# A change to a kernel

A Trainium2 kernel in Tile for eight cores. Each change is traced through the code before it is run; then its result is given, and at the end why.

## The reference

~~~python
import numpy as np
import jax
import jax.numpy as jnp
def _softmax(x, axis=-1):
    return jax.nn.softmax(x, axis=axis)
def _gelu(x):
    return jax.nn.gelu(x, approximate=True)
def _silu(x):
    return jax.nn.silu(x)
def _sigmoid(x):
    return jax.nn.sigmoid(x)
def _layernorm(x, axis=-1, eps=1e-05):
    m = jnp.mean(x, axis=axis, keepdims=True)
    v = jnp.var(x, axis=axis, keepdims=True)
    return (x - m) / jnp.sqrt(v + eps)
def _scatter_add(tgt, idx, src, axis=0):
    return tgt.at[idx].add(src)
def _segment_sum(src, seg, n):
    return jax.ops.segment_sum(src, seg, n)
kernel_name = 'mk_cond_resid_d2_seqx_r2_10ffca'
def setup_float32(seed: int=0):
    np.random.seed(seed)
    _w = jnp.asarray
    def _rec_inputs():
        import jax
        import jax.numpy as jnp
        _rk = jax.random.key(0)
        x = -7.109e-05 + 0.9999 * jax.random.normal(jax.random.fold_in(_rk, 1), (8, 1024, 512), jnp.float32)
        _lenS = 1024 - jax.random.randint(jax.random.fold_in(_rk, 7), (8,), 0, max(1, 1024 // 4) + 1, jnp.int32)
        _lenS2 = 1024 - jax.random.randint(jax.random.fold_in(_rk, 8), (8,), 0, max(1, 1024 // 4) + 1, jnp.int32)
        cond_1024 = -0.00356592 + 0.997978 * jax.random.normal(jax.random.fold_in(_rk, 11), (8, 512), jnp.float32)
        return (x, cond_1024)
    x, cond_1024 = _rec_inputs()
    def _L0_cond_setup():
        import jax, jax.numpy as jnp
        import numpy as np
        import math
        N, T, D, H = (128, 256, 512, 512)
        key = jax.random.key(0)
        k1, k2, k3, k4 = jax.random.split(key, 4)
        x = jax.random.normal(k1, (N, T, D), dtype=jnp.float32)
        h0 = jax.random.normal(k2, (N, H), dtype=jnp.float32)
        Wx = jax.random.normal(k3, (D, H), dtype=jnp.float32) / math.sqrt(D)
        Wh = jax.random.normal(k4, (H, H), dtype=jnp.float32) / math.sqrt(H)
        b = jnp.zeros((H,), dtype=jnp.float32)
        return {'x': x, 'h0': h0, 'Wx': Wx, 'Wh': Wh, 'b': b}
    _L0_cond_all = _L0_cond_setup()
    _L0_cond_in = {k: v for k, v in _L0_cond_all.items() if k in ('Wx', 'Wh', 'b')}
    del _L0_cond_all
    def _L1_cond_setup():
        import jax, jax.numpy as jnp
        import numpy as np
        N, T, D, H = (128, 256, 512, 512)
        key = jax.random.key(0)
        k1, k2, k3, k4 = jax.random.split(key, 4)
        x = jax.random.normal(k1, (N, T, D), dtype=jnp.float32)
        h0 = jax.random.normal(k2, (N, H), dtype=jnp.float32)
        Wx = jax.random.normal(k3, (D, H), dtype=jnp.float32) / np.sqrt(D)
        Wh = jax.random.normal(k4, (H, H), dtype=jnp.float32) / np.sqrt(H)
        b = jnp.zeros((H,), dtype=jnp.float32)
        return {'x': x, 'h0': h0, 'Wx': Wx, 'Wh': Wh, 'b': b}
    _L1_cond_all = _L1_cond_setup()
    _L1_cond_in = {k: v for k, v in _L1_cond_all.items() if k in ('Wx', 'Wh', 'b')}
    del _L1_cond_all
    return {'x': x, 'cond_1024': cond_1024, 'L0_cond_Wx': _L0_cond_in['Wx'], 'L0_cond_Wh': _L0_cond_in['Wh'], 'L0_cond_b': _L0_cond_in['b'], 'L1_cond_Wx': _L1_cond_in['Wx'], 'L1_cond_Wh': _L1_cond_in['Wh'], 'L1_cond_b': _L1_cond_in['b']}
def reference_float32(x, cond_1024, L0_cond_Wx, L0_cond_Wh, L0_cond_b, L1_cond_Wx, L1_cond_Wh, L1_cond_b):
    import jax
    import jax.numpy as jnp
    def _L0_cond_ref(x, h0, Wx, Wh, b):
        import jax, jax.numpy as jnp
        import numpy as np
        import math
        N, T, D, H = (128, 256, 512, 512)
        xW = jnp.einsum('ntd,dh->nth', x, Wx) + b
        def step(h_prev, xw_t):
            h_next = jnp.tanh(h_prev @ Wh + xw_t)
            return (h_next, h_next)
        _, hs = jax.lax.scan(step, h0, jnp.swapaxes(xW, 0, 1))
        return jnp.swapaxes(hs, 0, 1)
    def _L1_cond_ref(x, h0, Wx, Wh, b):
        import jax, jax.numpy as jnp
        import numpy as np
        N, T, D, H = (128, 256, 512, 512)
        xW = jnp.einsum('ntd,dh->tnh', x, Wx) + b
        def step(h, xw_t):
            h_next = jnp.tanh(h @ Wh + xw_t)
            return (h_next, h_next)
        _, hs = jax.lax.scan(step, h0, xW)
        return jnp.swapaxes(hs, 0, 1)
    x = x + _L0_cond_ref(x, cond_1024, L0_cond_Wx, L0_cond_Wh, L0_cond_b)
    x = x + _L1_cond_ref(x, cond_1024, L1_cond_Wx, L1_cond_Wh, L1_cond_b)
    return x
_drawn_inputs = setup_float32
def setup_float32(seed=0):
    import zlib
    import numpy as np
    out = dict(_drawn_inputs(seed))
    spreads = {'L0_cond_b': (0.0, 0.1), 'L1_cond_b': (0.0, 0.1)}
    factors = {}
    for name, (base, spread) in spreads.items():
        noise = np.random.default_rng([zlib.crc32(name.encode()), seed]).standard_normal(out[name].shape)
        drawn = base * np.exp(spread * noise) if base else spread * noise
        out[name] = jnp.asarray(drawn.astype(out[name].dtype))
    for name, factor in factors.items():
        out[name] = (out[name] * factor).astype(out[name].dtype)
    return out
def setup_inputs():
    return {k: jnp.asarray(v).astype(jnp.bfloat16) for k, v in setup_float32(0).items()}
def reference(**inputs):
    out = reference_float32(**{k: v.astype(jnp.float32) for k, v in inputs.items()})
    return jax.tree.map(lambda v: v.astype(jnp.bfloat16), out)
~~~

## The kernel

This version passes the check below.

~~~python
import concourse.bass as bass
import concourse.tile as tile
from concourse import mybir
from concourse.libnrt import PhysicalAddress, get_dma_mask_from_physical, logical_to_physical_core_id
from concourse.masks import make_identity
BF = mybir.dt.bfloat16
F32 = mybir.dt.float32
AF = mybir.ActivationFunctionType
ALU = mybir.AluOpType
ET = mybir.EngineType
T = 1024
D = 512
K = 4
L = 22
C = (T + L - 1) // L
NP = L // 2
CL = T - (C - 1) * L
WARM = (14, 13)
WARMUPS = 6
MO = 66
TOL = D * 2.0 ** -16
W2 = WARM[1]
ORDER = list(range(W2, L)) + list(range(W2))
def input_shard_spec():
    return {
        "x": (("core_a", "core_b", "hbm"), None, None),
        "cond_1024": (("core_a", "core_b", "hbm"), None),
    }
def cols(j):
    return C if j < CL else C - 1
def kernel(tc, ins, outs):
    nc = tc.nc
    x = ins["x"][0]
    out = outs[0][:, :, :]
    import contextlib
    st = contextlib.ExitStack()
    with st:
        pool = st.enter_context(tc.sbuf_pool(name="sb", bufs=1))
        wpool = st.enter_context(tc.sbuf_pool(name="warm", bufs=2))
        ps_chain = st.enter_context(tc.psum_pool(name="psc", bufs=1))
        ps_xw = st.enter_context(tc.psum_pool(name="psx", bufs=2))
        ps_tr = st.enter_context(tc.psum_pool(name="pst", bufs=2))
        rows = pool.tile([2 * C, NP, D], BF, name="rows")
        xs = [rows[:, i] for i in range(NP)]
        rows1 = pool.tile([C, NP, D], BF, name="rows1")
        own = [(rows[0:C] if j % 2 == 0 else rows1[:])[:, j // 2] for j in range(L)]
        wx = [pool.tile([128, K, D], BF, name=f"wx{l}") for l in range(2)]
        wht = pool.tile([128, 2, K, D], BF, name="wh")
        wh = [wht[:, l] for l in range(2)]
        bT = [pool.tile([128, K], BF, name=f"b{l}") for l in range(2)]
        h0T = pool.tile([128, K], BF, name="h0T")
        def load_x(engs, i, m=1):
            n = cols(2 * i)
            for jj in range(2):
                src = bass.AP(x.tensor, x.offset + (2 * i + jj) * D, [[L * D, n], [2 * D, m], [1, D]])
                engs[jj].dma_start(out=rows[jj * C:jj * C + n, i:i + m], in_=src)
        def load_w(eng, t, name, ks=range(K)):
            src = ins[name].rearrange("(k p) h -> p k h", p=128)
            ks = list(ks)
            eng.dma_start(out=t[:, ks[0]:ks[-1] + 1], in_=src[:, ks[0]:ks[-1] + 1])
        seq = [L - WARM[0] + s for s in range(WARM[0])] + list(range(L - WARM[0]))
        pairs = []
        for j in seq:
            if j // 2 not in pairs:
                pairs.append(j // 2)
        warmer = pool.tile([128, 512], BF, name="warmer")
        ident = pool.tile([128, 128], BF, name="ident")
        ones = pool.tile([128, 128], BF, name="ones")
        nc.vector.memset(warmer[:], 0.0)
        for i in [p for p in pairs if cols(2 * p) < C]:
            nc.vector.memset(rows[:, i], 0.0)
        nc.vector.memset(ones[:], 1.0)
        make_identity(nc, ident[:])
        with tc.manual_schedule(engines={ET.SP, ET.Activation}):
            load_x([nc.sync, nc.scalar], pairs[0])
            load_w(nc.sync, wx[0], "L0_cond_Wx")
            load_x([nc.sync, nc.scalar], pairs[1])
            load_w(nc.scalar, wh[0], "L0_cond_Wh")
            for i, m in ((6, 1), (7, 1), (8, 3), (0, 4)):
                load_x([nc.sync, nc.sync], i, m)
            with nc.allow_non_contiguous_dma(reason="state and bias columns"):
                nc.sync.dma_start(out=h0T[:], in_=ins["cond_1024"][0].rearrange("(k p) -> p k", p=128))
                nc.sync.dma_start(out=bT[1][:], in_=ins["L1_cond_b"].rearrange("(k p) -> p k", p=128))
            load_w(nc.sync, wx[1], "L1_cond_Wx")
            load_w(nc.sync, wh[1], "L1_cond_Wh")
        with nc.allow_non_contiguous_dma(reason="bias columns"):
            nc.gpsimd.dma_start(out=bT[0][:], in_=ins["L0_cond_b"].rearrange("(k p) -> p k", p=128))
        xTt = pool.tile([128, NP, K, 2, C], BF, name="xT")
        xT = [xTt[:, i] for i in range(NP)]
        x2f = pool.tile([128, NP * K * 2 * C + MO], BF, name="x2T")
        nc.gpsimd.memset(x2f[:, NP * K * 2 * C:], 0.0)
        x2Tt = x2f[:, 0:NP * K * 2 * C].rearrange("p (i k j c) -> p i k j c", i=NP, k=K, j=2)
        x2T = [x2Tt[:, i] for i in range(NP)]
        xwt = pool.tile([128, 2, L, K, C], F32, name="xw")
        xw = [[xwt[:, l, j] for j in range(L)] for l in range(2)]
        hTt = pool.tile([128, 2, NP, K, 2, C], BF, name="hT")
        hT = [[hTt[:, l, i] for i in range(NP)] for l in range(2)]
        wend = [pool.tile([128, K, C - l], BF, name=f"wend{l}") for l in range(2)]
        okl = pool.tile([128, 2], F32, name="okl")
        ok_mine = pool.tile([128, 1], F32, name="ok_mine")
        ok_all = pool.tile([128, 8, 1], F32, name="ok_all")
        ok_i = pool.tile([128, 1], mybir.dt.int32, name="ok_i")
        big = pool.tile([2 * C, 7, NP, D], BF, name="big")
        chain = [[ps_chain.tile([128, K, 128], F32, name=f"ch{l}{q}")[:, :, 0:C] for q in range(2)] for l in range(2)]
        def busy(n):
            for _ in range(n):
                pw = ps_xw.tile([128, 512], F32, name="pw", tag="pxw")
                nc.tensor.matmul(pw[:], lhsT=warmer[:, :128], rhs=warmer[:], start=True, stop=True)
        pts = {}
        def transposes(i, half):
            if half == 0:
                pts[i] = ps_tr.tile([128, K, 2 * C], BF, name="ptr", tag="pt")
            pt = pts[i]
            for m in (2 * half, 2 * half + 1):
                nc.tensor.transpose(pt[:, m, :], xs[i][:, m * 128:(m + 1) * 128], ident[0:2 * C, 0:2 * C])
            if half == 1:
                nc.vector.tensor_copy(xT[i].rearrange("p k j c -> p k (j c)"), pt[:])
        def xw_unit(l, j, direct=None):
            src = (xT if l == 0 else x2T)[j // 2]
            p = ps_xw.tile([128, K, 128], F32, name="pxw", tag="pxw")
            for m in range(K):
                for k in range(K):
                    nc.tensor.matmul(p[:, m, 0:C], lhsT=wx[l][:, k, m * 128:(m + 1) * 128],
                                     rhs=src[:, k, j % 2], start=(k == 0), stop=(k == K - 1))
            if direct is not None:
                nc.vector.tensor_tensor(out=chain[l][direct % 2][:, :, 1:C], in0=p[:, :, 0:C - 1],
                                        in1=bT[l][:].unsqueeze(2).to_broadcast([128, K, C - 1]), op=ALU.add)
            nc.vector.tensor_tensor(out=xw[l][j], in0=p[:, :, 0:C],
                                    in1=bT[l][:].unsqueeze(2).to_broadcast([128, K, C]), op=ALU.add)
        def add_out(j):
            i, jj = j // 2, j % 2
            n = C - 1 if j >= W2 else C
            nc.vector.tensor_tensor(out=x2T[i][:, :, jj, 0:n], in0=x2T[i][:, :, jj, 0:n], in1=hT[1][i][:, :, jj, 0:n],
                                    op=ALU.add)
        def out_rows_unit(j):
            p = ps_tr.tile([128, D], BF, name="pout", tag="pt")
            for m in range(K):
                o = ((j // 2 * K + m) * 2 + j % 2) * C
                nc.tensor.transpose(p[0:MO, m * 128:(m + 1) * 128], x2f[:, o:o + MO], ident[:])
            return p[0:C]
        state = {}
        def place(l, s):
            if l == 0:
                return (L - WARM[0] + s, 0, C - 1) if s < WARM[0] else (s - WARM[0], 0, C)
            return (s, 0, C - 1) if s < L else (s - L, 1, C)
        def seed(l, s):
            j, a, b = place(l, s)
            lo = 1 if l == 0 and s < WARM[0] else 0
            nc.vector.tensor_copy(chain[l][s % 2][:, :, lo:lo + b - a], xw[l][j][:, :, a:b])
        def step(l, s):
            W = WARM[l]
            j, a, b = place(l, s)
            lo = 1 if l == 0 and s < W else 0
            hi = lo + b - a
            bank = chain[l][s % 2]
            if l == 0 and s < W - 1:
                dst = wpool.tile([128, K, C], BF, name="hw", tag="hw")[:, :, lo:hi]
            elif s == W - 1:
                dst = wend[l][:, :, lo:hi]
            else:
                dst = hT[l][j // 2][:, :, j % 2, a:b]
            if l == 0 and s == 0:
                nc.scalar.activation(dst, xw[0][j][:, :, a:b], AF.Tanh)
            else:
                if l == 1 and s == 0:
                    prev, n = h0T[:].unsqueeze(2), 1
                else:
                    prev, n = state[l], hi - lo
                for m in range(K):
                    for k in range(K):
                        nc.tensor.matmul(bank[:, m, lo:lo + n], lhsT=wh[l][:, k, m * 128:(m + 1) * 128],
                                         rhs=prev[:, k], start=False, stop=(k == K - 1), skip_group_check=True)
                nc.scalar.activation(dst, bank[:, :, lo:hi], AF.Tanh)
            if l == 0 and s == W - 1:
                dst = wend[0][:, :, 0:C]
            state[l] = dst
        dchk = [pool.tile([128, K, C - 1 - l], F32, name=f"d{l}") for l in range(2)]
        dsq = [pool.tile([128, K, C - 1 - l], BF, name=f"dd{l}") for l in range(2)]
        def check_diff(l):
            end = hT[0][NP - 1][:, :, 1, 0:C - 1] if l == 0 else hT[1][(W2 - 1) // 2][:, :, (W2 - 1) % 2, 1:C - 1]
            nc.vector.tensor_tensor(out=dchk[l][:], in0=end, in1=wend[l][:, :, 1:C - l], op=ALU.subtract)
        def check_square(l):
            nc.vector.tensor_tensor(out=dsq[l][:], in0=dchk[l][:], in1=dchk[l][:], op=ALU.mult)
        def check_sum(l):
            n = C - 1 - l
            p = ps_tr.tile([128, n], F32, name="pchk", tag="pt")
            for k in range(K):
                nc.tensor.matmul(p[:], lhsT=ones[:], rhs=dsq[l][:, k], start=(k == 0), stop=(k == K - 1))
            le = pool.tile([128, n], F32, name=f"le{l}")
            nc.vector.tensor_scalar(le[:], p[:], TOL, None, op0=ALU.is_le)
            nc.vector.tensor_reduce(out=okl[:, l:l + 1], in_=le[:], axis=mybir.AxisListType.X, op=ALU.min)
        def add_x2(j):
            i, jj = j // 2, j % 2
            nc.vector.tensor_tensor(out=x2T[i][:, :, jj], in0=xT[i][:, :, jj], in1=hT[0][i][:, :, jj], op=ALU.add)
        S1, S2 = WARM[0] + L, WARM[1] + L
        with tc.manual_schedule(engines={ET.PE, ET.Activation, ET.DVE}):
            busy(WARMUPS)
            transposes(pairs[0], 0)
            transposes(pairs[0], 1)
            for l in range(2):
                for q in range(2):
                    nc.tensor.matmul(chain[l][q], lhsT=warmer[:, :128], start=True, stop=True, skip_group_check=True,
                                     rhs=warmer[:, :K * C].rearrange("p (a b) -> p a b", a=K))
            busy(1)
            xw_unit(0, seq[0])
            step(0, 0)
            transposes(pairs[1], 0)
            transposes(pairs[1], 1)
            xw_unit(0, seq[1], direct=1)
            xw_unit(0, seq[2], direct=2)
            def outputs(t):
                if t > W2:
                    p = out_rows_unit(ORDER[t - 1 - W2])
                if t >= W2:
                    add_out(ORDER[t - W2])
                if t > W2:
                    nc.vector.tensor_copy(own[ORDER[t - 1 - W2]], p)
            for s in range(1, S1):
                j = s - WARM[0]
                step(0, s)
                if s == 1:
                    transposes(pairs[2], 0)
                    transposes(pairs[2], 1)
                if s + 2 < L:
                    xw_unit(0, seq[s + 2])
                if j >= 1:
                    xw_unit(1, j - 1)
                if j >= 0:
                    add_x2(j)
                if j >= 1:
                    seed(1, j - 1)
                if s + 2 < S1:
                    seed(0, s + 2)
                if s == 2:
                    transposes(pairs[3], 0)
                    transposes(pairs[3], 1)
                elif s > 2 and (s + 5) // 2 < NP:
                    transposes(pairs[(s + 5) // 2], 1 - s % 2)
                if s == 4:
                    nc.gpsimd.tensor_copy(wend[0][:, :, 0:1], h0T[:].unsqueeze(2))
                if j >= 2:
                    step(1, j - 2)
                    if j - 2 == W2:
                        nc.vector.tensor_copy(hT[1][(W2 - 1) // 2][:, :, (W2 - 1) % 2, 0:1], wend[1][:, :, 0:1])
                    outputs(j - 2)
            xw_unit(1, L - 1)
            for t in range(L - 2, S2):
                step(1, t)
                outputs(t)
                if t == L - 2:
                    seed(1, t + 1)
                if t + 2 < S2:
                    seed(1, t + 2)
                if t == L + 2:
                    check_diff(0)
                elif t == L + 3:
                    check_square(0)
                elif t == L + 4:
                    check_sum(0)
            p = out_rows_unit(ORDER[-1])
            nc.vector.tensor_copy(own[ORDER[-1]], p)
            check_diff(1)
            check_square(1)
            check_sum(1)
            nc.vector.tensor_tensor(out=ok_mine[:], in0=okl[:, 0:1], in1=okl[:, 1:2], op=ALU.min)
        def out_rows(j, r):
            return bass.AP(out.tensor, out.offset + (r[0] * T + j) * D, [[L * D, cols(j)], [T * D, len(r)], [1, D]])
        def out_own(i, m, jj):
            return bass.AP(out.tensor, out.offset + (2 * i + jj) * D, [[L * D, cols(2 * i)], [2 * D, m], [1, D]])
        with tc.collective(replica_groups=[list(range(8))], shared_outs=[big[:], ok_all[:]], sems=L + 1) as cc:
            for arm in tc.SwitchCoreId([ET.Pool, ET.SP], n=512):
                rank = arm.logical % 8
                if rank == 0:
                    cc.wait_entry_barrier(synchronizes=[big[:]])
                    inc = 0
                    for r in range(1, 8):
                        src = logical_to_physical_core_id(arm.logical + r, arm.node_id_4)
                        mask = get_dma_mask_from_physical(src, arm.pa.phys)
                        inc += bin(mask).count("1")
                    def send_own(i0, m, jj):
                        n = cols(2 * i0 + jj)
                        nc.sync.dma_start(out=out_own(i0, m, jj), in_=(rows1 if jj else rows)[0:n, i0:i0 + m])
                    groups = {3: (0, 2), 7: (2, 2), 11: (4, 2)}
                    for j in ORDER:
                        if j >= W2 - 1:
                            send_own(j // 2, 1, j % 2)
                        p0 = (j % 2) * C
                        src = big[p0:p0 + C, :, j // 2, :]
                        cc.wait_inc(cc.sems[j], inc, acquire=[src])
                        nc.sync.dma_start(out=out_rows(j, range(1, 8)), in_=src[0:cols(j)])
                        if j in groups:
                            for jj in range(2):
                                send_own(*groups[j], jj)
                else:
                    dst = logical_to_physical_core_id(arm.logical - rank, arm.node_id_4)
                    pa = PhysicalAddress.from_phys(dst, arm.node_id_4)
                    mask = get_dma_mask_from_physical(arm.pa.phys, dst)
                    for j in ORDER:
                        p0 = (j % 2) * C
                        cc.remote_dma(big[p0:p0 + C, rank - 1, j // 2, :], own[j], remote_sem=cc.sems[j], pid=pa.pnc,
                                      routing_id=pa.rid, dma_engine_mask=mask)
            inc = cc.remote_dma_broadcast_einops(ok_all[:], ok_mine[:], remote_sem=cc.sems[L], repeat="R p f -> S p R f")
            cc.wait_inc(cc.sems[L], inc, acquire=[ok_all[:]])
        okm = pool.tile([128, 1], F32, name="okm")
        nc.vector.tensor_reduce(out=okm[:], in_=ok_all[:, :, 0], axis=mybir.AxisListType.X, op=ALU.min)
        nc.vector.tensor_copy(ok_i[:], okm[:])
        ok = nc.values_load(ok_i[0:1, 0:1], min_val=0, max_val=1,
                            skip_runtime_bounds_check_because="an integer made from 0.0 or 1.0")
        with tc.If(ok == 0):
            hb = [pool.tile([128, K], BF, name=f"hb{n}") for n in range(2)]
            pre = pool.tile([128, K], F32, name="pre")
            seqx = pool.tile([128, K], F32, name="seqx")
            nc.vector.tensor_copy(x2Tt, xTt[:])
            with tc.For_i(0, 2, 1) as l:
                nc.vector.tensor_copy(hb[0][:], h0T[:])
                with tc.For_i(0, C, 1) as c:
                    with tc.For_i(0, NP, 1) as i:
                        for jj in range(2):
                            p = ps_tr.tile([128, K], F32, name="pseq", tag="pt")
                            for m in range(K):
                                for k in range(K):
                                    nc.tensor.matmul(p[:, m:m + 1], lhsT=wht[:, bass.ds(l, 1), k, m * 128:(m + 1) * 128].squeeze(1),
                                                     rhs=hb[jj][:, k:k + 1], start=(k == 0), stop=(k == K - 1))
                            nc.vector.tensor_copy(
                                seqx[:].unsqueeze(1),
                                xwt[:, bass.ds(l, 1), bass.ds(2 * i + jj, 1), :, bass.ds(c, 1)].squeeze(4).squeeze(1))
                            nc.vector.tensor_tensor(out=pre[:], in0=p[:], in1=seqx[:], op=ALU.add)
                            nc.scalar.activation(hb[1 - jj][:], pre[:], AF.Tanh)
                            nc.vector.tensor_copy(hTt[:, bass.ds(l, 1), bass.ds(i, 1), :, jj, bass.ds(c, 1)].squeeze(4).squeeze(1),
                                                  hb[1 - jj][:].unsqueeze(1))
                nc.vector.tensor_tensor(out=x2Tt, in0=x2Tt, in1=hTt[:, bass.ds(l, 1)].squeeze(1), op=ALU.add)
                with tc.For_i(0, NP, 1) as i:
                    p = ps_xw.tile([128, K, 128], F32, name="pxwf", tag="pxw")
                    for m in range(K):
                        for k in range(K):
                            nc.tensor.matmul(p[:, m, 0:2 * C], lhsT=wx[1][:, k, m * 128:(m + 1) * 128],
                                             rhs=x2Tt[:, bass.ds(i, 1), k].rearrange("p i j c -> p (i j c)"),
                                             start=(k == 0), stop=(k == K - 1))
                    nc.vector.tensor_tensor(
                        out=xwt[:, 1, bass.ds(2 * i, 2)].rearrange("p j k c -> p k j c"),
                        in0=p[:, :, 0:2 * C].rearrange("p k (j c) -> p k j c", j=2),
                        in1=bT[1][:].unsqueeze(2).unsqueeze(3).to_broadcast([128, K, 2, C]), op=ALU.add)
            with tc.For_i(0, NP, 1) as i:
                p = ps_tr.tile([128, D], BF, name="poutf", tag="pt")[0:2 * C]
                for m in range(K):
                    nc.tensor.transpose(p[:, m * 128:(m + 1) * 128],
                                        x2Tt[:, bass.ds(i, 1), m].rearrange("p i j c -> p (i j c)"), ident[:])
                nc.vector.tensor_copy(rows[:, bass.ds(i, 1)].squeeze(1), p)
            for i0, n in ((0, 4), (4, 4), (8, 3)):
                fb = big[:].rearrange("p r i d -> p (r i d)")[:, 0:8 * n * D].rearrange("p (r f) -> p r f", r=8)
                mine = rows[:, i0:i0 + n].rearrange("p i d -> p (i d)")
                with tc.collective(replica_groups=[list(range(8))], shared_outs=[fb], sems=1) as cf:
                    inc = cf.remote_dma_broadcast_einops(fb, mine, remote_sem=cf.sems[0], repeat="R p f -> S p R f")
                    cf.wait_inc(cf.sems[0], inc, acquire=[fb])
                for j in range(2 * i0, 2 * (i0 + n)):
                    p0 = (j % 2) * C
                    src = fb[p0:p0 + cols(j), :, (j // 2 - i0) * D:(j // 2 - i0 + 1) * D]
                    nc.gpsimd.dma_start(out=out_rows(j, range(8)), in_=src)
~~~

## The check

Each version is built for the chip and then run in the instruction-level simulator with its race detector on. The run must end, and the outputs must be finite and agree with the reference within bounds. A version can fail by a data race, a semaphore race, a deadlock, NaN or inf, wrong values, a read of memory that it has not written, or a refusal by the build. The simulator fills memory that was never written with NaN and refuses most reads of bytes that still belong to an earlier tile. Tile gives a tile its slot at its first write; tiles of one tag take their slots in the order in which the code first writes them, while other ready work may be reordered; a deadlock over slots is found when the kernel is built.

## Change 1, to the kernel above

~~~diff
--- before.py
+++ after.py
@@ -17,10 +17,10 @@
 CL = T - (C - 1) * L
 WARM = (14, 13)
 WARMUPS = 6
-MO = 66
 TOL = D * 2.0 ** -16
 W2 = WARM[1]
 ORDER = list(range(W2, L)) + list(range(W2))
+GROUPS = [(W2,)] + [(j, j + 1) for j in list(range(W2 + 1, L, 2)) + list(range(0, W2 - 1, 2))] + [(W2 - 1,)]
 def input_shard_spec():
     return {
         "x": (("core_a", "core_b", "hbm"), None, None),
@@ -42,8 +42,6 @@
         ps_tr = st.enter_context(tc.psum_pool(name="pst", bufs=2))
         rows = pool.tile([2 * C, NP, D], BF, name="rows")
         xs = [rows[:, i] for i in range(NP)]
-        rows1 = pool.tile([C, NP, D], BF, name="rows1")
-        own = [(rows[0:C] if j % 2 == 0 else rows1[:])[:, j // 2] for j in range(L)]
         wx = [pool.tile([128, K, D], BF, name=f"wx{l}") for l in range(2)]
         wht = pool.tile([128, 2, K, D], BF, name="wh")
         wh = [wht[:, l] for l in range(2)]
@@ -87,9 +85,7 @@
             nc.gpsimd.dma_start(out=bT[0][:], in_=ins["L0_cond_b"].rearrange("(k p) -> p k", p=128))
         xTt = pool.tile([128, NP, K, 2, C], BF, name="xT")
         xT = [xTt[:, i] for i in range(NP)]
-        x2f = pool.tile([128, NP * K * 2 * C + MO], BF, name="x2T")
-        nc.gpsimd.memset(x2f[:, NP * K * 2 * C:], 0.0)
-        x2Tt = x2f[:, 0:NP * K * 2 * C].rearrange("p (i k j c) -> p i k j c", i=NP, k=K, j=2)
+        x2Tt = pool.tile([128, NP, K, 2, C], BF, name="x2T")
         x2T = [x2Tt[:, i] for i in range(NP)]
         xwt = pool.tile([128, 2, L, K, C], F32, name="xw")
         xw = [[xwt[:, l, j] for j in range(L)] for l in range(2)]
@@ -127,17 +123,20 @@
                                         in1=bT[l][:].unsqueeze(2).to_broadcast([128, K, C - 1]), op=ALU.add)
             nc.vector.tensor_tensor(out=xw[l][j], in0=p[:, :, 0:C],
                                     in1=bT[l][:].unsqueeze(2).to_broadcast([128, K, C]), op=ALU.add)
-        def add_out(j):
-            i, jj = j // 2, j % 2
-            n = C - 1 if j >= W2 else C
+        def add_out(g):
+            i, jj = g[0] // 2, slice(g[0] % 2, g[-1] % 2 + 1)
+            n = C - 1 if g[0] >= W2 else C
             nc.vector.tensor_tensor(out=x2T[i][:, :, jj, 0:n], in0=x2T[i][:, :, jj, 0:n], in1=hT[1][i][:, :, jj, 0:n],
                                     op=ALU.add)
-        def out_rows_unit(j):
-            p = ps_tr.tile([128, D], BF, name="pout", tag="pt")
+        def out_rows_unit(g):
+            p = ps_tr.tile([2 * C, D], BF, name="pout", tag="pt")
             for m in range(K):
-                o = ((j // 2 * K + m) * 2 + j % 2) * C
-                nc.tensor.transpose(p[0:MO, m * 128:(m + 1) * 128], x2f[:, o:o + MO], ident[:])
-            return p[0:C]
+                nc.tensor.transpose(p[:, m * 128:(m + 1) * 128], x2T[g[0] // 2][:, m].rearrange("p j c -> p (j c)"),
+                                    ident[:])
+            return p
+        def save_rows(g, p):
+            n = C if g[-1] % 2 == 0 else 2 * C
+            nc.vector.tensor_copy(rows[0:n, g[0] // 2], p[0:n])
         state = {}
         def place(l, s):
             if l == 0:
@@ -208,21 +207,27 @@
             transposes(pairs[1], 1)
             xw_unit(0, seq[1], direct=1)
             xw_unit(0, seq[2], direct=2)
+            ends = {g[-1]: g for g in GROUPS}
             def outputs(t):
-                if t > W2:
-                    p = out_rows_unit(ORDER[t - 1 - W2])
-                if t >= W2:
-                    add_out(ORDER[t - W2])
-                if t > W2:
-                    nc.vector.tensor_copy(own[ORDER[t - 1 - W2]], p)
+                g, h = (ends.get(ORDER[u - W2]) if u >= W2 else None for u in (t - 1, t))
+                if g:
+                    p = out_rows_unit(g)
+                if h:
+                    add_out(h)
+                if g:
+                    save_rows(g, p)
+            units = iter(seq[3:])
+            halves = iter([(p, h) for p in pairs[4:] for h in range(2)])
             for s in range(1, S1):
                 j = s - WARM[0]
                 step(0, s)
                 if s == 1:
                     transposes(pairs[2], 0)
                     transposes(pairs[2], 1)
-                if s + 2 < L:
-                    xw_unit(0, seq[s + 2])
+                for _ in range(2 if 10 <= s <= 13 else 1):
+                    u = next(units, None)
+                    if u is not None:
+                        xw_unit(0, u)
                 if j >= 1:
                     xw_unit(1, j - 1)
                 if j >= 0:
@@ -234,31 +239,34 @@
                 if s == 2:
                     transposes(pairs[3], 0)
                     transposes(pairs[3], 1)
-                elif s > 2 and (s + 5) // 2 < NP:
-                    transposes(pairs[(s + 5) // 2], 1 - s % 2)
+                elif s > 2:
+                    for _ in range(2 if s in (5, 7, 9) else 1):
+                        ph = next(halves, None)
+                        if ph is not None:
+                            transposes(*ph)
                 if s == 4:
                     nc.gpsimd.tensor_copy(wend[0][:, :, 0:1], h0T[:].unsqueeze(2))
                 if j >= 2:
                     step(1, j - 2)
                     if j - 2 == W2:
                         nc.vector.tensor_copy(hT[1][(W2 - 1) // 2][:, :, (W2 - 1) % 2, 0:1], wend[1][:, :, 0:1])
-                    outputs(j - 2)
+                    if s < S1 - 1:
+                        outputs(j - 2)
             xw_unit(1, L - 1)
+            seed(1, L - 1)
+            outputs(L - 3)
             for t in range(L - 2, S2):
                 step(1, t)
-                outputs(t)
-                if t == L - 2:
-                    seed(1, t + 1)
                 if t + 2 < S2:
                     seed(1, t + 2)
-                if t == L + 2:
+                outputs(t)
+                if t == L + 3:
                     check_diff(0)
-                elif t == L + 3:
+                elif t == L + 5:
                     check_square(0)
-                elif t == L + 4:
+                elif t == L + 7:
                     check_sum(0)
-            p = out_rows_unit(ORDER[-1])
-            nc.vector.tensor_copy(own[ORDER[-1]], p)
+            save_rows(GROUPS[-1], out_rows_unit(GROUPS[-1]))
             check_diff(1)
             check_square(1)
             check_sum(1)
@@ -267,7 +275,7 @@
             return bass.AP(out.tensor, out.offset + (r[0] * T + j) * D, [[L * D, cols(j)], [T * D, len(r)], [1, D]])
         def out_own(i, m, jj):
             return bass.AP(out.tensor, out.offset + (2 * i + jj) * D, [[L * D, cols(2 * i)], [2 * D, m], [1, D]])
-        with tc.collective(replica_groups=[list(range(8))], shared_outs=[big[:], ok_all[:]], sems=L + 1) as cc:
+        with tc.collective(replica_groups=[list(range(8))], shared_outs=[big[:], ok_all[:]], sems=len(GROUPS) + 1) as cc:
             for arm in tc.SwitchCoreId([ET.Pool, ET.SP], n=512):
                 rank = arm.logical % 8
                 if rank == 0:
@@ -279,28 +287,31 @@
                         inc += bin(mask).count("1")
                     def send_own(i0, m, jj):
                         n = cols(2 * i0 + jj)
-                        nc.sync.dma_start(out=out_own(i0, m, jj), in_=(rows1 if jj else rows)[0:n, i0:i0 + m])
-                    groups = {3: (0, 2), 7: (2, 2), 11: (4, 2)}
-                    for j in ORDER:
-                        if j >= W2 - 1:
-                            send_own(j // 2, 1, j % 2)
-                        p0 = (j % 2) * C
-                        src = big[p0:p0 + C, :, j // 2, :]
-                        cc.wait_inc(cc.sems[j], inc, acquire=[src])
-                        nc.sync.dma_start(out=out_rows(j, range(1, 8)), in_=src[0:cols(j)])
-                        if j in groups:
+                        nc.sync.dma_start(out=out_own(i0, m, jj), in_=rows[jj * C:jj * C + n, i0:i0 + m])
+                    later = {1: (0, 2), 3: (2, 2), 5: (4, 2)}
+                    for g, sem in zip(GROUPS, cc.sems):
+                        i = g[0] // 2
+                        if i > 5:
+                            for j in g:
+                                send_own(i, 1, j % 2)
+                        src = big[g[0] % 2 * C:(g[-1] % 2 + 1) * C, :, i, :]
+                        cc.wait_inc(sem, inc, acquire=[src])
+                        for j in g:
+                            p0 = j % 2 * C
+                            nc.sync.dma_start(out=out_rows(j, range(1, 8)), in_=big[p0:p0 + cols(j), :, i, :])
+                        if i in later:
                             for jj in range(2):
-                                send_own(*groups[j], jj)
+                                send_own(*later[i], jj)
                 else:
                     dst = logical_to_physical_core_id(arm.logical - rank, arm.node_id_4)
                     pa = PhysicalAddress.from_phys(dst, arm.node_id_4)
                     mask = get_dma_mask_from_physical(arm.pa.phys, dst)
-                    for j in ORDER:
-                        p0 = (j % 2) * C
-                        cc.remote_dma(big[p0:p0 + C, rank - 1, j // 2, :], own[j], remote_sem=cc.sems[j], pid=pa.pnc,
+                    for g, sem in zip(GROUPS, cc.sems):
+                        a, b, i = g[0] % 2 * C, (g[-1] % 2 + 1) * C, g[0] // 2
+                        cc.remote_dma(big[a:b, rank - 1, i, :], rows[a:b, i], remote_sem=sem, pid=pa.pnc,
                                       routing_id=pa.rid, dma_engine_mask=mask)
-            inc = cc.remote_dma_broadcast_einops(ok_all[:], ok_mine[:], remote_sem=cc.sems[L], repeat="R p f -> S p R f")
-            cc.wait_inc(cc.sems[L], inc, acquire=[ok_all[:]])
+            inc = cc.remote_dma_broadcast_einops(ok_all[:], ok_mine[:], remote_sem=cc.sems[-1], repeat="R p f -> S p R f")
+            cc.wait_inc(cc.sems[-1], inc, acquire=[ok_all[:]])
         okm = pool.tile([128, 1], F32, name="okm")
         nc.vector.tensor_reduce(out=okm[:], in_=ok_all[:, :, 0], axis=mybir.AxisListType.X, op=ALU.min)
         nc.vector.tensor_copy(ok_i[:], okm[:])
~~~

### Trace

1. The hunks in order.
   - `MO` goes and `GROUPS` comes.
   - `rows1` and `own` go.
   - `x2f` with its zeroed tail goes; `x2Tt` becomes a tile.
   - `add_out`, `out_rows_unit` and `save_rows` work on groups (`x2T`, PSUM tag "pt", `rows`).
   - `outputs` looks up group ends.
   - Layer 0 projections and transposes come from iterators (tags "pxw", "pt").
   - The tail moves `seed(1, L - 1)`, `outputs(L - 3)` and the check steps.
   - The collective uses `len(GROUPS) + 1` semaphores and sends from `rows`.

2. Constants: C = 47, CL = 12, NP = 11, W2 = 13, L = 22. `GROUPS` is (13,), (14,15) to (20,21), (0,1) to (10,11), (12,): 1 + 4 + 6 + 1 = 12 groups covering all 22 values of j. With 13 semaphores, `zip(GROUPS, cc.sems)` takes indices 0 to 11 and `cc.sems[-1]` is index 12, so none is shared.

3. Does `add_out` run only after both halves exist? `ends` has keys 13, 15, 17, 19, 21, 1, ..., 11, 12.
   - First: t = 13 gives h = (13,), slice(1, 2), n = 46.
   - Middle: t = 15 gives (14,15), slice(0, 2); steps 14 and 15 have written `hT[1][7]` columns 0 to 45, and n = 46.
   - Later: t = 23 gives (0,1) with n = 47. Column 0 came from steps 0 and 1, columns 1 to 46 from steps 22 and 23.
   - Last: t = 34 gives (12,). Its column 0 was copied from `wend[1]` after step 13, and step 34 wrote the rest.
   
   The two-half operand [128,4,2,46] has even k and j strides that merge to eight runs of 46, so its shape is modest for the Vector engine.

4. Is `x2T` altered before layer 1's projection reads it? `xw_unit(1, j-1)` runs at j = s - 14 and `step(1, j-2)` follows. The add for (14,15) falls at j = 17, when projection 15 has been issued at j = 16. The add for (18,19) is t = 19: the loop skips it at s = 35, and `outputs(L - 3)` issues it once. The add for (20,21), t = 21, comes after `xw_unit(1, L - 1)`. All reads precede the writes in code order, and Tile tracks the accesses.

5. Group (13,) transposes all of `x2T[6]`, j = 12 included. Is that half written? `add_x2(12)` is at s = 26 and the transpose at t = 14, s = 30. Column 46 holds finite data, since `rows` was zeroed for pairs with `cols` below 47 and layer 0's real steps write all 47 columns. `save_rows` puts 94 partitions into `rows[:, 6]`, with unfinished values in partitions 0 to 46. Are those ever sent? For (13,) the sender uses a = 47, b = 94. Group (12,) later rewrites 0:47 and sends a = 0, b = 47. The unfinished half never leaves.

6. Operand legality. `p` is [94, 512] bf16, 1024 bytes, within one bank. Each transpose takes [128, 94] contiguous elements to p[:, 128m:128m+128]; 128 is even and 4-byte aligned, which suits the paired 2-byte writes that the Trainium skill's PSUM page describes for transposes. The copy starts at partition 0 in both operands. Only DMAs start at partition 47.

7. Does `rows` still hold x when overwritten? The first save is at s = 30, and all input transposes have been issued by s = 13 (step 8). Those reads are tracked as a write-after-read. Rank 0's odd rows are now `rows[47:47+n]`, as `save_rows` lays them out.

8. Units and halves. `pairs` = 4..10, 0..3, and seq[n] needs pair index n // 2. Halves: s = 3, 4 give index 4; s = 5 gives all of 5; s = 6 gives 6h0; s = 7 gives 6h1, 7h0; s = 8 gives 7h1; s = 9 gives all of 8; s = 10, 11 give 9; s = 12, 13 give 10. Units: s = 1 gives seq[3], s = 9 gives seq[11], s = 10 gives 12 and 13 (index 6, done at 7), s = 11 gives 14 and 15 (7, done at 8), s = 12 gives 16 and 17 (8, done at 9), s = 13 gives 18 and 19 (9, done at 11), s = 14 gives 20 (10, done at 13), s = 15 gives 21. `seed(0, s+2)` always finds its seq[s+2] already produced.

9. Could slots deadlock? Tag "pxw" has two slots; three units in one trip need the first one's DVE add, which waits for its PE matmuls and earlier DVE work. Tag "pt" has at most one open input tile plus the next at s = 7. In the tail, PE transposes of g wait for the earlier DVE add; the later DVE save waits for those transposes. No backward edge appears.

10. Chain banks in the tail: `seed(1, 21)` writes bank 1 after `step(1, 19)` was issued at s = 35, and before step 21. `seed(1, 22)` follows step 20 on bank 0. Then t + 2 continues to 34. Each step has exactly one seed. The has-written bits set by the opening `start=True` matmuls are untouched. Check steps at t = 25, 27, 29 keep diff, square, sum order.

11. Remote transfers: source `rows[a:b, i]` and destination `big[a:b, rank - 1, i, :]` have equal shapes, 47 or 94 partitions. The wait's `inc` still sums mask bits over seven senders, one transfer each per semaphore. Whether partition count affects that count is not in the printed lines; the mask is the only input to `inc`. The acquired span covers each row DMA: for (13,) 47:94 covers 47:93. Own rows: i = 7 to 10 and both singles of 6 are sent at once, pairs 0 to 5 through `later` after groups i = 1, 3, 5, whose own data precedes them.

12. `x2Tt` as a bare tile is passed to `nc.vector.tensor_copy(x2Tt, xTt[:])` and to `tensor_tensor(out=x2Tt, in0=x2Tt, ...)` in the fallback, where it used to be a view. Does the builder take a tile without `[:]`? Every other operand printed is a slice, so no printed line settles it; nothing shown refuses it. The removed zero tail has no remaining reader, since transposes stop at 94 columns.

13. No certain fault was found. The riskiest new access is the two-visit use of `rows[:, 6]`; it closes on `a, b, i = g[0] % 2 * C, (g[-1] % 2 + 1) * C, g[0] // 2`, which sends only the finished half. The residual doubt is the bare tile, a build refusal if anything. A pass is expected.

Verdict before the run: it passes the check (chance of passing: 82 in 100).

### Result

The version passed the check.

## Why change 1 passed

A near version gave wrong values:

~~~text
AssertionError: relative error 1.497642e-01 > 2e-2
assert 0.1497642118507463 < 0.02
~~~

From that version to this one:

~~~diff
--- before.py
+++ after.py
@@ -255,9 +255,8 @@
             xw_unit(1, L - 1)
             seed(1, L - 1)
-            seed(1, L)
             outputs(L - 3)
             for t in range(L - 2, S2):
                 step(1, t)
-                if L < t + 2 < S2:
+                if t + 2 < S2:
                     seed(1, t + 2)
                 outputs(t)
~~~

The easiest place to break is the rewrite of layer 1's two chain banks. `seed(l, s)` copies a step's input projection into `chain[l][s % 2]`, and `step(l, s)` adds its matmuls there with `start=False`. By the Trainium skill's PSUM page, a matmul without `first_mm` adds where the written bit is set, and a VectorE write leaves the bits alone. So bank 0 must hold step 20's seed until step 20's tanh has read it.

Seed 20 is issued at s = 35, writing `xw[1][20][:, :, 0:46]` into columns 0 to 45. The passing loop runs `step(1, t)` before `if t + 2 < S2:` and `seed(1, t + 2)`, so at t = 20 seed 22 reaches bank 0 only after step 20.

The near version issued `seed(1, L)` ahead of the loop. Its source, `xw[1][0][:, :, 1:47]`, covers the same columns of the same bank. Step 20 then used that projection instead of its own. Since `L < t + 2 < S2` skipped seed 22 at t = 20, step 22 added to step 20's leftover sum. All of this is ordered and finite, which fits "relative error 1.497642e-01 > 2e-2". The message names no step; the code order of the differing lines gives the cause. Not run on a chip.

The trace in hindsight. Step 10 decided it: "`seed(1, 22)` follows step 20 on bank 0" is the order the near version broke. Step 13 ranked `rows[:, 6]` as the riskiest access; that access does close on the quoted send slice.

Step 9 is false in "three units in one trip": the loop issues at most two. Trips s = 10 to 13 issue two layer 0 units and no layer 1 unit; s = 15 issues `seq[21]` and `xw_unit(1, 0)`; from s = 16 there is one.

The pass settles step 12's doubt, that the build accepts `x2Tt` without `[:]`. It also settles step 11's, that `inc` from the masks serves 47 and 94 partitions in the simulator. Both steps had left these to lines not printed.

To carry over. When seeds of alternating PSUM accumulation banks are moved earlier, check for each bank that the next seed is issued after the step that still accumulates into and reads it; ordered accesses can still give wrong sums.
